# A change to a kernel

A Trainium2 kernel in raw Bass. Each change is traced through the code before it is run; then its result is given, and at the end why.

## The inputs

From the reference program:

~~~python
kernel_name = 'mk_early_fusion_d1_tok_img1024_r4_dc9029'
~~~

The reference program's inputs, by name, type and shape:

~~~text
x: float32 [32, 3, 96, 96]
txt: float32 [32, 77, 256]
L0_tok_Wp: float32 [768, 256]
L0_tok_bp: float32 [256]
L0_tok_ln1_g: float32 [768]
L0_tok_ln1_b: float32 [768]
L0_tok_ln2_g: float32 [256]
L0_tok_ln2_b: float32 [256]
L0_attn_Wq: float32 [256, 256]
L0_attn_Wk: float32 [256, 256]
L0_attn_Wv: float32 [256, 256]
L0_attn_Wproj: float32 [256, 256]
L0_attn_lq1: float32 [16]
L0_attn_lk1: float32 [16]
L0_attn_lq2: float32 [16]
L0_attn_lk2: float32 [16]
L0_ffn_w_gate: float32 [704, 256]
L0_ffn_w_up: float32 [704, 256]
L0_ffn_w_down: float32 [256, 704]
~~~

## The kernel

This version passes the check below. Parts that the changes do not touch are left out, as marked.

~~~python
import math
from contextlib import ExitStack
from functools import partial
import concourse.bass as bass
import numpy as np
from concourse import mybir
F32 = mybir.dt.float32
F32R = mybir.dt.float32r
I32 = mybir.dt.int32
ALU = mybir.AluOpType
ACT = mybir.ActivationFunctionType
AXX = mybir.AxisListType.X
P = 128
NSEQ, C_IN, HW, PATCH = 32, 3, 96, 16
SIDE = HW // PATCH
NIMG = SIDE * SIDE
NTXT = 77
T = NIMG + NTXT
D = 256
KD = D // P
PD = PATCH * PATCH * C_IN
KP = PD // P
NPATCH = NSEQ * NIMG
PT = NPATCH // P
ROWS = NSEQ * T
FT = (ROWS + P - 1) // P
LAST = ROWS - (FT - 1) * P
HX = D + 2
NH = 8
SH = 2 * NH
HD = D // SH
VD = D // NH
GS = 4
NG = SH // GS
CH = P // HD
INTER = 704
KI = (INTER + P - 1) // P
HALF = INTER // 2
BLK = 16
NB_X = D // BLK
NB_H = INTER // BLK
LN_EPS = 1e-5
RMS_EPS = float(np.finfo(np.float32).eps)
LAMBDA_INIT = 0.8 - 0.6 * math.exp(-0.3 * 4)
CODE = 2.0 ** -22
EXPONENT, HALF_BIT = 0x7F800000, 0x00400000
SHORT = 1.0 + 2.0 ** -21
MIN_SCALE = 1e-12
def after(engine, sem, value):
    if not (isinstance(value, int) and value <= 0):
        engine.wait_ge(sem, value)
def blocks(ap, n):
    return ap.rearrange("p (b e) -> p b e", e=n)
def spread(ap, n):
    return ap.unsqueeze(2).broadcast_to([ap.shape[0], ap.shape[1], n])
def pass_wait(engine, passed):
    engine.sem_inc(passed, 1)
def newton(dve, root_made, step, i, v, r, a, b, rs):
# ... lines 59 to 62 left out
    dve.wait_ge(step, 3 * i + 2)
    dve.scalar_tensor_tensor(rs, b, 1.5, r, ALU.add, ALU.mult).then_inc(step, 1)
    dve.wait_ge(step, 3 * i + 3)
def early_fusion(nc, patches, txt, wp, bp, g1, b1, g2, b2, wqkv_t, wproj_t, lambdas, wgu, wdown,
                 cos_sin, out):
    h_dram = nc.dram_tensor("h_dram", (NPATCH, D), F32).ap()
    h2_dram = nc.dram_tensor("h2_dram", (FT * P, HX), F32).ap()
    with ExitStack() as ctx:
        def local(stack, name, shape, dt=F32):
            return stack.enter_context(nc.sbuf_tensor(name, shape, dt))
        sb = partial(local, ctx)
        def sem(name):
            return ctx.enter_context(nc.semaphore(name))
        dve_passed, pool_passed = sem("dve_passed"), sem("pool_passed")
        bank4 = ctx.enter_context(nc.psum_tensor("bank4", [P, 4, 512], F32))
        bank2 = ctx.enter_context(nc.psum_tensor("bank2", [P, 2, 512], F32))
        bank_a = ctx.enter_context(nc.psum_tensor("bank_a", [P, 512], F32))
        bank_b = ctx.enter_context(nc.psum_tensor("bank_b", [P, 512], F32))
        ident = sb("ident", [P, P])
# ... lines 82 to 85 left out
        wd_hi, wd_lo = sb("wd_hi", [P, KI, D], F32R), sb("wd_lo", [P, KI, D], F32R)
        trig = sb("trig", [P, 2, HD])
        lam = sb("lam", [P, 1])
        def split3(pe, dst, a_hi, a_lo, w_hi, w_lo, chunks):
            passes = [(a, w, k) for k in range(chunks) for a, w in ((a_hi, w_hi), (a_hi, w_lo), (a_lo, w_hi))]
            for n, (a, w, k) in enumerate(passes):
                last = pe.matmul(dst, a(k), w(k), start=(n == 0), stop=(n == len(passes) - 1))
            return last
# ... lines 94 to 101 left out
        bias = sb("bias", [P, D])
# ... lines 103 to 111 left out
        NW = 11 * D + 2 * INTER
# ... lines 113 to 117 left out
        s_px, s_wp, s_small, s_raw, s_wf = sem("px_loaded"), sem("wp_loaded"), sem("small_loaded"), sem("raw_loaded"), sem("wf_loaded")
# ... lines 119 to 148 left out
            def _(sp):
                sp.dma_start(px[:], patches[0:P, :]).then_inc(s_px, 16)
                sp.dma_start(wp_sb[:], wp.rearrange("(k p) n -> p k n", p=P)).then_inc(s_wp, 16)
                for i, (g, dst) in enumerate(((g1, gb1[:, 0, :]), (b1, gb1[:, 1, :]))):
                    with nc.allow_non_contiguous_dma("a column of gains"):
                        sp.dma_start(dst, g.rearrange("(k p) -> p k", p=P)).then_inc(s_small, 16)
                sp.dma_start(bias[:], bp.partition_broadcast(P)).then_inc(s_small, 16)
                sp.dma_start(gb2[:, 0, :], g2.partition_broadcast(P)).then_inc(s_small, 16)
                sp.dma_start(gb2[:, 1, :], b2.partition_broadcast(P)).then_inc(s_small, 16)
                sp.dma_start(trig[0:T], cos_sin).then_inc(s_small, 16)
                for i, l in enumerate(lambdas):
                    sp.dma_start(lq[:, i, :], l.partition_broadcast(P)).then_inc(s_small, 16)
                sp.dma_start(wf[:, 0:11 * D].rearrange("p (j n) -> p j n", j=11),
                             wgu.rearrange("(j p) n -> p j n", p=P)).then_inc(s_wf, 16)
                sp.dma_start(wf[:, 11 * D:NW].rearrange("p (r n) -> p r n", r=KD),
                             wdown.rearrange("(r p) n -> p r n", p=P)).then_inc(s_wf, 16)
                sp.dma_start(wqkv_raw[:], wqkv_t.rearrange("(k p) n -> p k n", p=P)).then_inc(s_raw, 16)
                sp.dma_start(wproj_raw[:], wproj_t.rearrange("(k p) n -> p k n", p=P)).then_inc(s_raw, 16)
                sp.wait_ge(s_zero, 1)
                sp.dma_start(h2_dram[ROWS:FT * P, :], zrow[0:FT * P - ROWS, :]).then_inc(s_zpad, 16)
                with sp.Fori(1, PT) as i:
                    sp.wait_ge(s_pn, i)
                    sp.dma_start(px[:], patches[bass.ts(i, P), :]).then_inc(s_px, 16)
                    sp.wait_ge(s_y4, i)
                    sp.dma_start(h_dram[bass.ts(i - 1, P), :], y4[:]).then_inc(s_tst, 16)
                sp.wait_ge(s_y4, PT)
                sp.dma_start(h_dram[(PT - 1) * P:PT * P, :], y4[:]).then_inc(s_tst, 16)
                sp.wait_ge(s_tst, 16 * PT)
                sp.wait_ge(s_zpad, 16)
# ... lines 178 to 278 left out
            def _(act):
                act.preload_act_table_set("natural_log_exp_and_others")
                def root(v, log, r, s_v, s_log, s_r, i):
                    act.wait_ge(s_v, i + 1)
                    act.activation(log, v, ACT.Ln).then_inc(s_log, 1)
                    act.wait_ge(s_log, i + 1)
                    act.activation(r, log, ACT.Exp, scale=-0.5).then_inc(s_r, 1)
                def patch_root(i):
                    root(v1[:], r1[:], r1[:], s_v1, s_lnexp_a, s_r1, i)
                def patch_copy(i):
                    act.wait_ge(s_ptr, i + 1)
                    after(act, s_tok, i)
                    act.activation(p_t[:].rearrange("p (b k) n -> p b (k n)", b=2), bank2[:, :, 0:KP // 2 * P],
                                   ACT.Copy).then_inc(s_pev, 1)
                patch_root(0)
                patch_copy(0)
                with act.Fori(0, PT - 1) as i:
                    patch_root(i + 1)
                    root(v2[:], r2[:], r2[:], s_v2, s_lnexp_b, s_r2, i)
                    patch_copy(i + 1)
                root(v2[:], r2[:], r2[:], s_v2, s_lnexp_b, s_r2, PT - 1)
                act.wait_ge(s_lam, 3)
                act.activation(lexp[:], ldot[:], ACT.Exp).then_inc(s_lexp, 1)
                act.wait_ge(s_cen, 4)
                act.activation(wqkv_hi[:], wqkv_raw[:], ACT.Copy).then_inc(s_whi, 1)
                act.activation(wproj_hi[:], wproj_raw[:], ACT.Copy).then_inc(s_whi, 1)
                act.wait_ge(s_q, 5)
                act.activation(wf[:], wn, ACT.Copy, scale=CODE).then_inc(s_q_act, 1)
                for n, (srcs, dsts) in enumerate(wgroups):
                    act.wait_ge(s_wtr, n + 1)
                    for hi, lo, at, width, rows in dsts:
                        i = act.activation(hi, weight_ps[n % 2][0:rows, at:at + width], ACT.Copy)
                    i.then_inc(s_wev, 1)
            @block.gpsimd
            def _(pool):
                pool.memset(ident[:], 0.0).then_inc(s_ident, 1)
                pool.memset(head_rows[:], 1.0).then_inc(s_ident, 1)
                pool.wait_ge(s_ident, 2)
                pool.affine_select(out=ident[:], in_=ident[:], compare_op=ALU.not_equal, fill=1.0, base=0,
                                   pattern=[[-1, P]], channel_multiplier=1).then_inc(s_ident, 1)
                pool.affine_select(out=head_rows[:], in_=head_rows[:], compare_op=ALU.is_ge, fill=0.0, base=0,
                                   pattern=[[-HD, CH]], channel_multiplier=1).then_inc(s_ident, 1)
                pool.wait_ge(s_ident, 4)
                pool.affine_select(out=head_rows[:], in_=head_rows[:], compare_op=ALU.is_ge, fill=0.0, base=HD - 1,
                                   pattern=[[HD, CH]], channel_multiplier=-1).then_inc(s_ident, 1)
                pool.wait_ge(s_small, 16 * 10)
                def gain(i):
                    after(pool, s_y4, i)
                    pool.wait_ge(s_y2, i + 1)
                    pool.tensor_tensor(y3[:], y2[:], gb2[:, 0, :], ALU.mult).then_inc(s_y3, 1)
                    pool.wait_ge(s_y3, i + 1)
                    after(pool, s_tst, 16 * i)
                    pool.tensor_tensor(y4[:], y3[:], gb2[:, 1, :], ALU.add).then_inc(s_y4, 1)
                gain(0)
                with pool.Fori(1, PT) as i:
                    gain(i)
# ... lines 335 to 379 left out
        NV = 2 + NH + 2 * SH
        var, root, root_a, root_b, rstd = (sb(f"var_{i}", [P, NV]) for i in range(5))
        HEADS, QK = slice(2, 2 + NH), slice(2 + NH, NV)
        moments = sb("moments", [P, 2, 2])
# ... lines 384 to 392 left out
        h2 = sb("h2", [P, HX])
# ... lines 394 to 405 left out
        FIRST, LAST_STEP = -3, NSEQ + 2
        def pipeline(engine, steps):
            for b in range(FIRST, 4):
                steps(b)
# ... lines 410 to 413 left out
        def has_roots(b):
            return isinstance(b, int) is False or FIRST + 1 <= b <= LAST_STEP
        def has(b, lo, hi):
            return not isinstance(b, int) or lo <= b <= hi
        def seq(b, n):
            return has(b, -n, NSEQ - 1 - n)
        def xo_chunks(b):
            return slice(0 if seq(b, 2) else KD, 2 * KD if seq(b, -2) else KD)
        with nc.Block() as block:
            @block.sync
            def _(sp):
                def load_rows(dst, b, loaded):
                    sp.dma_start(dst[0:NIMG, :], h_dram[bass.ds(b * NIMG, NIMG), :]).then_inc(loaded, 16)
                    sp.dma_start(dst[NIMG:T, :], txt[bass.ds(b * NTXT, NTXT), :]).then_inc(loaded, 16)
                def steps(b):
                    if seq(b, -3):
                        sp.wait_ge(m["h2_ready"], b - 2)
                        sp.dma_start(h2_dram[bass.ds((b - 3) * T, T - 1), :], h2[0:T - 1, :]).then_inc(m["h2_stored"], 16)
                        sp.dma_start(h2_dram[bass.ds((b - 3) * T + T - 1, 1), :], h2[T - 1:T, :]).then_inc(m["h2_stored"], 16)
                    if seq(b, 3):
                        after(sp, m["ln_applied"], b + 3)
                        load_rows(hx, b + 3, m["hx_loaded"])
                    if seq(b, -1):
                        after(sp, m["h2_added"], b - 1)
                        load_rows(hr, b - 1, m["hr_loaded"])
                pipeline(sp, steps)
                sp.wait_ge(m["h2_stored"], 32 * NSEQ)
# ... lines 441 to 491 left out
                def steps(b):
                    if seq(b, 2) or seq(b, -2):
                        transposes(b)
                    if seq(b, 0):
                        scores(b, 0)
                        scores(b, 1)
                    if seq(b, 2):
                        qk(b)
                    if seq(b, -2):
                        project(b)
                    if seq(b, 0):
                        scores(b, 2)
                        scores(b, 3)
                    if seq(b, 1):
                        qk_transposes(b)
                    if seq(b, 0):
                        pv(b, 0)
                        pv(b, 1)
                    if seq(b, 2):
                        v(b)
                    if seq(b, 0):
                        pv(b, 2)
                        pv(b, 3)
                pipeline(pe, steps)
            @block.scalar
            def _(act):
# ... lines 518 to 551 left out
                def v_stage(b):
                    act.wait_ge(m["v_made"], b + 2)
                    after(act, m["v_moved"], b + 1)
                    act.activation(v_next[0:T, :], v_ps[0:T, :], ACT.Copy).then_inc(m["v_staged"], 1)
                def z_square(b):
                    act.wait_ge(m["mix_step"], 5 * b)
                    act.activation(z2[0:T, :], z[0:T, :], ACT.Square).then_inc(m["z_squared"], 1)
                def steps(b):
                    if seq(b, 2) or seq(b, -2):
                        xo_high(b)
                    if seq(b, 0):
                        exps(b, 0)
                    if seq(b, 1):
                        v_stage(b)
                    if seq(b, 0):
                        exps(b, 1)
                    if seq(b, 2):
                        squares(b)
                    if seq(b, -1):
                        z_square(b)
                    if seq(b, 0):
                        exps(b, 2)
                        exps(b, 3)
                    if seq(b, 1):
                        k_copy(b)
                    if has_roots(b + 1):
                        roots(b + 1)
                    if seq(b, 1):
                        q_blocks(b)
                pipeline(act, steps)
            @block.gpsimd
            def _(pool):
                sn = trig[0:T, 1, :].rearrange("p (two d) -> p two d", two=2)
                def join_moments(b):
                    pool.wait_ge(m["newton"], 3 * b + 9)
                    pass_wait(pool, pool_passed)
                    pool.tensor_copy(h2[0:T, D:D + 1], moments[0:T, 1, 0:1])
                    pool.tensor_copy(h2[0:T, D + 1:D + 2], rstd[0:T, 1:2]).then_inc(m["h2_ready"], 1)
                def sines(b):
                    pool.wait_ge(m["qk_scaled"], b + 2)
# ... lines 592 to 604 left out
                def v_move(b):
# ... lines 606 to 609 left out
                    pass_wait(pool, pool_passed)
                    pool.tensor_copy(v_sb[0:T, :, 0:VD], blocks(v_next[0:T, :], VD)).then_inc(m["v_moved"], 1)
                def steps(b):
                    if seq(b, -3):
                        join_moments(b)
                    if seq(b, 1):
                        sines(b)
                    if seq(b, 0):
                        for g in range(NG):
                            mask(b, g)
                    if seq(b, 1):
                        v_move(b)
# ... lines 622 to 636 left out
                def ln_apply(b):
                    dve.tensor_scalar(xn[0:T, :], hx[0:T, :], moments[0:T, 0, 0:1], rstd[0:T, 0:1], ALU.subtract,
                                      ALU.mult).then_inc(m["ln_applied"], 1)
# ... lines 640 to 712 left out
                def steps(b):
                    if has_roots(b):
                        newton_step(b)
                    if seq(b, 2):
                        ln_apply(b)
                    if seq(b, -2):
                        o_apply(b)
                    if seq(b, 1):
                        scale_qk(b)
                        cosines(b)
                    if seq(b, 2) or seq(b, -2):
                        xo_low(b)
                    if seq(b, -1):
                        mix(b)
                    if seq(b, 1):
                        rope_sum(b)
                    if seq(b, 3):
                        ln_sums(b)
                    if seq(b, -1):
                        z_sums(b)
                    if seq(b, -2):
                        residual(b)
                    if seq(b, 2):
                        qk_sums(b)
                    if seq(b, -2):
                        out_sums(b)
                    if seq(b, -1):
                        z_var(b)
                    if seq(b, 2):
                        qk_var(b)
                    if has(b, FIRST, LAST_STEP - 1):
                        variances(b)
# ... lines 745 to 748 left out
        xb, rb = sb("xb", [P, HX]), sb("rb", [P, D])
        xa, x_quot, x_exp, x_small, x_sum, x_code, x_deq = (sb(f"fx_{i}", [P, D]) for i in range(7))
        x_amax, x_short, x_scale, x_inv = (sb(f"fxb_{i}", [P, NB_X]) for i in range(4))
        fx_hi, fx_lo = sb("fx_hi", [P, KD, P], F32R), sb("fx_lo", [P, KD, P], F32R)
        gate, hid, h_quot, h_exp, h_small, h_sum, h_code = (sb(f"fh_{i}", [P, INTER]) for i in range(7))
        h_deq = sb("h_deq", [P, KI * P])
        h_amax, h_short, h_scale, h_inv = (sb(f"fhb_{i}", [P, NB_H]) for i in range(4))
        fh_hi, fh_lo = sb("fh_hi", [P, KI, P], F32R), sb("fh_lo", [P, KI, P], F32R)
        res = sb("res", [P, D])
        gate_ps = bank4[:, 0:2, 0:HALF]
        up_ps = bank4[:, 2:4, 0:HALF]
        down_ps = bank_a[:, 0:D]
        fxt_ps = bank_b[:, 0:KD * P]
        names = ("x_loaded r_loaded stored x_normed x_scales x_quot x_exp x_small x_sum x_coded x_deq xt_made "
                 "xt_high xt_low gate_made up_made silu_made hidden_made h_scales h_quot h_exp h_small h_sum h_coded "
                 "h_deq ht_made ht_high ht_low down_made out_made pad_zeroed")
        f = {n: sem("f_" + n) for n in names.split()}
        def ffn_pipeline(engine, steps):
            steps(-1)
            steps(0)
            with engine.Fori(1, FT - 1) as t:
                steps(t)
            steps(FT - 1)
            steps(FT)
        with nc.Block() as block:
            @block.sync
            def _(sp):
                def load(t):
                    after(sp, f["x_normed"], t)
                    sp.dma_start(xb[:], h2_dram[bass.ds(t * P, P), :]).then_inc(f["x_loaded"], 16)
                def load_residual(t):
                    after(sp, f["out_made"], t)
                    sp.dma_start(rb[:], h2_dram[bass.ds(t * P, P), 0:D]).then_inc(f["r_loaded"], 16)
                def store(t, rows):
                    sp.wait_ge(f["out_made"], t + 1)
                    sp.dma_start(out[bass.ds(t * P, rows), :], res[0:rows, :]).then_inc(f["stored"], 16)
                load(0)
                load(1)
                load_residual(0)
                load(2)
                with sp.Fori(3, FT) as t:
                    load(t)
                    store(t - 3, P)
                    load_residual(t - 2)
                for t in range(FT - 3, FT):
                    store(t, P if t < FT - 1 else LAST)
                    if t < FT - 1:
                        load_residual(t + 1)
                sp.wait_ge(f["stored"], 16 * FT)
            @block.vector
            def _(dve):
                dve.memset(h_deq[:, INTER:KI * P], 0.0).then_inc(f["pad_zeroed"], 1)
                def scales(i, src, amax, short, scale, inv, made, used):
                    dve.tensor_reduce(amax[:], blocks(src[:], BLK), AXX, ALU.max,
                                      apply_absolute_value=True).then_inc(f[made], 1)
                    dve.wait_ge(f[made], 4 * i + 1)
                    dve.tensor_scalar(short[:], amax[:], SHORT / 6.0, MIN_SCALE, ALU.mult, ALU.max).then_inc(f[made], 1)
                    after(dve, f[used], i)
                    dve.tensor_scalar(scale[:], amax[:], -1.0 / (6.0 * CODE), -MIN_SCALE / CODE,
                                      ALU.mult, ALU.min).then_inc(f[made], 1)
                    dve.wait_ge(f[made], 4 * i + 2)
                    dve.reciprocal(inv[:], short[:]).then_inc(f[made], 1)
                def codes(i, quot, exp, small, total, code, s_quot, s_exp, s_small, s_sum, s_coded, used):
                    dve.wait_ge(f[s_quot], i + 1)
                    dve.tensor_scalar(exp[:].bitcast(I32), quot[:].bitcast(I32), EXPONENT, HALF_BIT,
                                      ALU.bitwise_and, ALU.bitwise_or).then_inc(f[s_exp], 1)
                    dve.wait_ge(f[s_exp], i + 1)
                    dve.wait_ge(f[s_small], i + 1)
                    dve.scalar_tensor_tensor(total[:], exp[:], 1.5, small[:], ALU.max, ALU.add).then_inc(f[s_sum], 1)
                    dve.wait_ge(f[s_sum], i + 1)
                    after(dve, f[used], i)
                    dve.scalar_tensor_tensor(code[:], exp[:], 1.5, total[:], ALU.max,
                                             ALU.subtract).then_inc(f[s_coded], 1)
                def x_norm(t):
                    dve.wait_ge(f["x_loaded"], 16 * t + 16)
                    dve.tensor_scalar(xa[:], xb[:, 0:D], xb[:, D:D + 1], xb[:, D + 1:D + 2], ALU.subtract,
                                      ALU.mult).then_inc(f["x_normed"], 1)
                    dve.wait_ge(f["x_normed"], t + 1)
                    scales(t, xa, x_amax, x_short, x_scale, x_inv, "x_scales", "x_deq")
                    dve.wait_ge(f["x_scales"], 4 * t + 4)
                    dve.tensor_tensor(blocks(x_quot[:], BLK), blocks(xa[:], BLK), spread(x_inv[:], BLK),
                                      ALU.mult).then_inc(f["x_quot"], 1)
                    codes(t, x_quot, x_exp, x_small, x_sum, x_code, "x_quot", "x_exp", "x_small", "x_sum", "x_coded", "x_deq")
                def hidden(t):
                    dve.wait_ge(f["silu_made"], t + 1)
                    dve.wait_ge(f["up_made"], t + 1)
                    after(dve, f["h_quot"], t)
                    after(dve, f["h_scales"], 4 * t)
                    dve.tensor_tensor(hid[:].rearrange("p (a n) -> p a n", a=2), up_ps,
                                      gate[:].rearrange("p (a n) -> p a n", a=2), ALU.mult).then_inc(f["hidden_made"], 1)
                    dve.wait_ge(f["hidden_made"], t + 1)
                    scales(t, hid, h_amax, h_short, h_scale, h_inv, "h_scales", "h_deq")
                def h_low(t):
                    dve.wait_ge(f["ht_high"], t + 1)
                    dve.tensor_tensor(fh_lo[:].rearrange("p k n -> p (k n)"), bank2[:].rearrange("p a n -> p (a n)")[:, 0:KI * P],
                                      fh_hi[:].bitcast(F32).rearrange("p k n -> p (k n)"), ALU.subtract).then_inc(f["ht_low"], 1)
                def add_residual(t):
                    dve.wait_ge(f["down_made"], t + 1)
                    dve.wait_ge(f["r_loaded"], 16 * t + 16)
                    after(dve, f["stored"], 16 * t)
                    dve.tensor_tensor(res[:], down_ps, rb[:], ALU.add).then_inc(f["out_made"], 1)
                def x_low(t):
                    dve.wait_ge(f["xt_high"], t + 1)
                    dve.tensor_tensor(fx_lo[:].rearrange("p k n -> p (k n)"), fxt_ps,
                                      fx_hi[:].bitcast(F32).rearrange("p k n -> p (k n)"), ALU.subtract).then_inc(f["xt_low"], 1)
                def steps(t):
                    if has(t, -1, FT - 2):
                        x_norm(t + 1)
                    if has(t, 0, FT - 1):
                        hidden(t)
                    if has(t, 1, FT):
                        h_low(t - 1)
                    if has(t, 0, FT - 1):
                        codes(t, h_quot, h_exp, h_small, h_sum, h_code, "h_quot", "h_exp", "h_small", "h_sum", "h_coded", "h_deq")
                    if has(t, 1, FT):
                        add_residual(t - 1)
                    if has(t, -1, FT - 2):
                        x_low(t + 1)
                ffn_pipeline(dve, steps)
            @block.gpsimd
            def _(pool):
                def x_dequantise(t):
                    pool.wait_ge(f["x_coded"], t + 1)
                    after(pool, f["xt_made"], t)
                    pool.tensor_tensor(blocks(x_deq[:], BLK), blocks(x_code[:], BLK), spread(x_scale[:], BLK),
                                       ALU.mult).then_inc(f["x_deq"], 1)
                def h_quotient(t):
                    pool.wait_ge(f["h_scales"], 4 * t + 4)
                    after(pool, f["h_sum"], t)
                    pool.tensor_tensor(blocks(h_quot[:], BLK), blocks(hid[:], BLK), spread(h_inv[:], BLK),
                                       ALU.mult).then_inc(f["h_quot"], 1)
                def h_dequantise(t):
                    pool.wait_ge(f["h_coded"], t + 1)
                    after(pool, f["ht_made"], t)
                    pool.tensor_tensor(blocks(h_deq[:, 0:INTER], BLK), blocks(h_code[:], BLK), spread(h_scale[:], BLK),
                                       ALU.mult).then_inc(f["h_deq"], 1)
                def steps(t):
                    if has(t, -1, FT - 2):
                        x_dequantise(t + 1)
                    if has(t, 0, FT - 1):
                        h_quotient(t)
                        h_dequantise(t)
                ffn_pipeline(pool, steps)
            @block.scalar
            def _(act):
                act.preload_act_table(ACT.Silu)
                def x_shrink(t):
                    act.wait_ge(f["x_quot"], t + 1)
                    after(act, f["x_sum"], t)
                    act.activation(x_small[:], x_quot[:], ACT.Copy, scale=CODE).then_inc(f["x_small"], 1)
                def silu(t):
                    act.wait_ge(f["gate_made"], t + 1)
                    after(act, f["hidden_made"], t)
                    act.activation(gate[:].rearrange("p (a n) -> p a n", a=2), gate_ps, ACT.Silu).then_inc(f["silu_made"], 1)
                def h_high(t):
                    act.wait_ge(f["ht_made"], t + 1)
                    after(act, f["down_made"], t)
                    act.activation(fh_hi[:].rearrange("p k n -> p (k n)"), bank2[:].rearrange("p a n -> p (a n)")[:, 0:KI * P],
                                   ACT.Copy).then_inc(f["ht_high"], 1)
                def h_shrink(t):
                    act.wait_ge(f["h_quot"], t + 1)
                    after(act, f["h_sum"], t)
                    act.activation(h_small[:], h_quot[:], ACT.Copy, scale=CODE).then_inc(f["h_small"], 1)
                def x_high(t):
                    act.wait_ge(f["xt_made"], t + 1)
                    after(act, f["up_made"], t)
                    act.activation(fx_hi[:].rearrange("p k n -> p (k n)"), fxt_ps, ACT.Copy).then_inc(f["xt_high"], 1)
                def steps(t):
                    if has(t, -1, FT - 2):
                        x_shrink(t + 1)
                    if has(t, 0, FT - 1):
                        silu(t)
                    if has(t, 1, FT):
                        h_high(t - 1)
                    if has(t, 0, FT - 1):
                        h_shrink(t)
                    if has(t, -1, FT - 2):
                        x_high(t + 1)
                ffn_pipeline(act, steps)
            @block.tensor
            def _(pe):
                def gate_up(t):
                    pe.wait_ge(f["xt_low"], t + 1)
                    after(pe, f["silu_made"], t)
                    hi, lo = (lambda k: fx_hi[:, k, :]), (lambda k: fx_lo[:, k, :])
                    for n in range(4):
                        if n == 2:
                            after(pe, f["hidden_made"], t)
                        cols = slice(n * HALF, (n + 1) * HALF)
                        mm = split3(pe, bank4[:, n, 0:HALF], hi, lo, lambda k: wgu_hi[:, k, cols],
                                    lambda k: wgu_lo[:, k, cols], KD)
                        if n == 1:
                            mm.then_inc(f["gate_made"], 1)
                    mm.then_inc(f["up_made"], 1)
                def h_transposes(t):
                    pe.wait_ge(f["h_deq"], t + 1)
                    after(pe, f["ht_low"], t)
                    for k in range(KI):
                        mm = pe.transpose(bank2[:, k // 4, k % 4 * P:(k % 4 + 1) * P], h_deq[:, k * P:(k + 1) * P], ident[:])
                    mm.then_inc(f["ht_made"], 1)
                def down(t):
                    pe.wait_ge(f["ht_low"], t + 1)
                    after(pe, f["out_made"], t)
                    split3(pe, down_ps, lambda k: fh_hi[:, k, :], lambda k: fh_lo[:, k, :],
                           lambda k: wd_hi[:, k, :], lambda k: wd_lo[:, k, :], KI).then_inc(f["down_made"], 1)
                def x_transposes(t):
                    pe.wait_ge(f["x_deq"], t + 1)
                    after(pe, f["xt_low"], t)
                    for k in range(KD):
                        mm = pe.transpose(fxt_ps[:, k * P:(k + 1) * P], x_deq[:, k * P:(k + 1) * P], ident[:])
                    mm.then_inc(f["xt_made"], 1)
                def steps(t):
                    if has(t, 0, FT - 1):
                        gate_up(t)
                    if has(t, 1, FT):
                        h_transposes(t - 1)
                        down(t - 1)
                    if has(t, -1, FT - 2):
                        x_transposes(t + 1)
                pe.wait_ge(f["pad_zeroed"], 1)
                ffn_pipeline(pe, steps)
        part.close()
def kernel(x, txt, L0_tok_Wp, L0_tok_bp, L0_tok_ln1_g, L0_tok_ln1_b, L0_tok_ln2_g, L0_tok_ln2_b,
# ... lines 972 to 994 left out
    aps = {k: nc.dram_tensor("in_" + k, v.shape, mybir.dt.from_np(v.dtype), kind="ExternalInput").ap()
           for k, v in data.items()}
    out = nc.dram_tensor("out", (ROWS, D), F32, kind="ExternalOutput").ap()
# ... lines 998 to 1002 left out
~~~

## The check

Each version is built for the chip and then run in the instruction-level simulator with its race detector on. The run must end, and the outputs must be finite and agree with the reference within bounds. A version can fail by a data race, a semaphore race, a deadlock, NaN or inf, wrong values, a read of memory that it has not written, or a refusal by the build. The simulator fills memory that was never written with NaN and refuses most reads of bytes that still belong to an earlier tile.

## Change 1, to the kernel above

~~~diff
--- before.py
+++ after.py
@@ -86,10 +86,10 @@
         wd_hi, wd_lo = sb("wd_hi", [P, KI, D], F32R), sb("wd_lo", [P, KI, D], F32R)
         trig = sb("trig", [P, 2, HD])
         lam = sb("lam", [P, 1])
-        def split3(pe, dst, a_hi, a_lo, w_hi, w_lo, chunks):
+        def split3(pe, dst, a_hi, a_lo, w_hi, w_lo, chunks, start=True):
             passes = [(a, w, k) for k in range(chunks) for a, w in ((a_hi, w_hi), (a_hi, w_lo), (a_lo, w_hi))]
             for n, (a, w, k) in enumerate(passes):
-                last = pe.matmul(dst, a(k), w(k), start=(n == 0), stop=(n == len(passes) - 1))
+                last = pe.matmul(dst, a(k), w(k), start=(start and n == 0), stop=(n == len(passes) - 1))
             return last
         part = ExitStack()
         sb = partial(local, part)
@@ -412,7 +412,7 @@
             for b in range(NSEQ - 3, LAST_STEP + 1):
                 steps(b)
         def has_roots(b):
-            return isinstance(b, int) is False or FIRST + 1 <= b <= LAST_STEP
+            return has(b, FIRST + 1, LAST_STEP)
         def has(b, lo, hi):
             return not isinstance(b, int) or lo <= b <= hi
         def seq(b, n):
@@ -585,7 +585,7 @@
                 def join_moments(b):
                     pool.wait_ge(m["newton"], 3 * b + 9)
                     pass_wait(pool, pool_passed)
-                    pool.tensor_copy(h2[0:T, D:D + 1], moments[0:T, 1, 0:1])
+                    pool.tensor_scalar(h2[0:T, D:D + 1], moments[0:T, 1, 0:1], rstd[0:T, 1:2], -1.0, ALU.mult, ALU.mult)
                     pool.tensor_copy(h2[0:T, D + 1:D + 2], rstd[0:T, 1:2]).then_inc(m["h2_ready"], 1)
                 def sines(b):
                     pool.wait_ge(m["qk_scaled"], b + 2)
@@ -759,212 +759,231 @@
         up_ps = bank4[:, 2:4, 0:HALF]
         down_ps = bank_a[:, 0:D]
         fxt_ps = bank_b[:, 0:KD * P]
-        names = ("x_loaded r_loaded stored x_normed x_scales x_quot x_exp x_small x_sum x_coded x_deq xt_made "
-                 "xt_high xt_low gate_made up_made silu_made hidden_made h_scales h_quot h_exp h_small h_sum h_coded "
-                 "h_deq ht_made ht_high ht_low down_made out_made pad_zeroed")
+        ht_ps = bank2[:].rearrange("p a n -> p (a n)")[:, 0:KI * P]
+        names = ("x_loaded r_loaded stored x_normed x_amax x_short x_scaled x_inv x_quot x_exp x_small x_sum x_coded x_deq xt_made "
+                 "xt_high xt_low gate_made up_made silu_made hidden_made h_amax h_short h_scaled h_inv h_quot h_exp h_small h_sum "
+                 "h_coded h_deq ht_made ht_high ht_low down_made out_made pad_zeroed")
         f = {n: sem("f_" + n) for n in names.split()}
         def ffn_pipeline(engine, steps):
-            steps(-1)
-            steps(0)
-            with engine.Fori(1, FT - 1) as t:
+            for t in range(-2, 3):
                 steps(t)
-            steps(FT - 1)
-            steps(FT)
+            with engine.Fori(3, FT - 2) as t:
+                steps(t)
+            for t in range(FT - 2, FT + 2):
+                steps(t)
+        def tile(t, n):
+            return has(t, -n, FT - 1 - n)
         with nc.Block() as block:
             @block.sync
             def _(sp):
                 def load(t):
-                    after(sp, f["x_normed"], t)
-                    sp.dma_start(xb[:], h2_dram[bass.ds(t * P, P), :]).then_inc(f["x_loaded"], 16)
+                    after(sp, f["x_normed"], t + 2)
+                    sp.dma_start(xb[:], h2_dram[bass.ds((t + 2) * P, P), :]).then_inc(f["x_loaded"], 16)
                 def load_residual(t):
-                    after(sp, f["out_made"], t)
-                    sp.dma_start(rb[:], h2_dram[bass.ds(t * P, P), 0:D]).then_inc(f["r_loaded"], 16)
-                def store(t, rows):
-                    sp.wait_ge(f["out_made"], t + 1)
-                    sp.dma_start(out[bass.ds(t * P, rows), :], res[0:rows, :]).then_inc(f["stored"], 16)
-                load(0)
-                load(1)
-                load_residual(0)
-                load(2)
-                with sp.Fori(3, FT) as t:
-                    load(t)
-                    store(t - 3, P)
-                    load_residual(t - 2)
-                for t in range(FT - 3, FT):
-                    store(t, P if t < FT - 1 else LAST)
-                    if t < FT - 1:
-                        load_residual(t + 1)
+                    after(sp, f["down_made"], t - 1)
+                    sp.dma_start(rb[:], h2_dram[bass.ds((t - 1) * P, P), 0:D]).then_inc(f["r_loaded"], 16)
+                def store(t):
+                    rows = LAST if isinstance(t, int) and t - 2 == FT - 1 else P
+                    sp.wait_ge(f["out_made"], t - 1)
+                    sp.dma_start(out[bass.ds((t - 2) * P, rows), :], res[0:rows, :]).then_inc(f["stored"], 16)
+                def steps(t):
+                    if tile(t, 2):
+                        load(t)
+                    if tile(t, -1):
+                        load_residual(t)
+                    if tile(t, -2):
+                        store(t)
+                ffn_pipeline(sp, steps)
                 sp.wait_ge(f["stored"], 16 * FT)
             @block.vector
             def _(dve):
                 dve.memset(h_deq[:, INTER:KI * P], 0.0).then_inc(f["pad_zeroed"], 1)
-                def scales(i, src, amax, short, scale, inv, made, used):
-                    dve.tensor_reduce(amax[:], blocks(src[:], BLK), AXX, ALU.max,
+                def amax(src, dst, made):
+                    dve.tensor_reduce(dst[:], blocks(src[:], BLK), AXX, ALU.max,
                                       apply_absolute_value=True).then_inc(f[made], 1)
-                    dve.wait_ge(f[made], 4 * i + 1)
-                    dve.tensor_scalar(short[:], amax[:], SHORT / 6.0, MIN_SCALE, ALU.mult, ALU.max).then_inc(f[made], 1)
-                    after(dve, f[used], i)
-                    dve.tensor_scalar(scale[:], amax[:], -1.0 / (6.0 * CODE), -MIN_SCALE / CODE,
+                def short(amax_of, dst, made):
+                    dve.tensor_scalar(dst[:], amax_of[:], SHORT / 6.0, MIN_SCALE, ALU.mult, ALU.max).then_inc(f[made], 1)
+                def scale(amax_of, dst, made):
+                    dve.tensor_scalar(dst[:], amax_of[:], -1.0 / (6.0 * CODE), -MIN_SCALE / CODE,
                                       ALU.mult, ALU.min).then_inc(f[made], 1)
-                    dve.wait_ge(f[made], 4 * i + 2)
-                    dve.reciprocal(inv[:], short[:]).then_inc(f[made], 1)
-                def codes(i, quot, exp, small, total, code, s_quot, s_exp, s_small, s_sum, s_coded, used):
-                    dve.wait_ge(f[s_quot], i + 1)
+                def exponent(quot, exp, made):
                     dve.tensor_scalar(exp[:].bitcast(I32), quot[:].bitcast(I32), EXPONENT, HALF_BIT,
-                                      ALU.bitwise_and, ALU.bitwise_or).then_inc(f[s_exp], 1)
-                    dve.wait_ge(f[s_exp], i + 1)
-                    dve.wait_ge(f[s_small], i + 1)
-                    dve.scalar_tensor_tensor(total[:], exp[:], 1.5, small[:], ALU.max, ALU.add).then_inc(f[s_sum], 1)
-                    dve.wait_ge(f[s_sum], i + 1)
-                    after(dve, f[used], i)
-                    dve.scalar_tensor_tensor(code[:], exp[:], 1.5, total[:], ALU.max,
-                                             ALU.subtract).then_inc(f[s_coded], 1)
-                def x_norm(t):
-                    dve.wait_ge(f["x_loaded"], 16 * t + 16)
-                    dve.tensor_scalar(xa[:], xb[:, 0:D], xb[:, D:D + 1], xb[:, D + 1:D + 2], ALU.subtract,
-                                      ALU.mult).then_inc(f["x_normed"], 1)
-                    dve.wait_ge(f["x_normed"], t + 1)
-                    scales(t, xa, x_amax, x_short, x_scale, x_inv, "x_scales", "x_deq")
-                    dve.wait_ge(f["x_scales"], 4 * t + 4)
+                                      ALU.bitwise_and, ALU.bitwise_or).then_inc(f[made], 1)
+                def rounded(exp, small, total, made):
+                    dve.scalar_tensor_tensor(total[:], exp[:], 1.5, small[:], ALU.max, ALU.add).then_inc(f[made], 1)
+                def codes(exp, total, code, made):
+                    dve.scalar_tensor_tensor(code[:], exp[:], 1.5, total[:], ALU.max, ALU.subtract).then_inc(f[made], 1)
+                def x_maxima(t):
+                    dve.wait_ge(f["x_normed"], t + 3)
+                    amax(xa, x_amax, "x_amax")
+                    dve.wait_ge(f["x_amax"], t + 3)
+                    short(x_amax, x_short, "x_short")
+                    after(dve, f["x_deq"], t + 2)
+                    scale(x_amax, x_scale, "x_scaled")
+                    dve.wait_ge(f["x_short"], t + 3)
+                    dve.reciprocal(x_inv[:], x_short[:]).then_inc(f["x_inv"], 1)
+                def x_quotient(t):
+                    dve.wait_ge(f["x_inv"], t + 3)
                     dve.tensor_tensor(blocks(x_quot[:], BLK), blocks(xa[:], BLK), spread(x_inv[:], BLK),
                                       ALU.mult).then_inc(f["x_quot"], 1)
-                    codes(t, x_quot, x_exp, x_small, x_sum, x_code, "x_quot", "x_exp", "x_small", "x_sum", "x_coded", "x_deq")
+                def x_exponent(t):
+                    dve.wait_ge(f["x_quot"], t + 3)
+                    exponent(x_quot, x_exp, "x_exp")
+                def x_round(t):
+                    dve.wait_ge(f["x_exp"], t + 3)
+                    dve.wait_ge(f["x_small"], t + 3)
+                    rounded(x_exp, x_small, x_sum, "x_sum")
+                def x_codes(t):
+                    dve.wait_ge(f["x_sum"], t + 3)
+                    codes(x_exp, x_sum, x_code, "x_coded")
+                def x_low(t):
+                    dve.wait_ge(f["xt_high"], t + 2)
+                    dve.tensor_tensor(fx_lo[:].rearrange("p k n -> p (k n)"), fxt_ps,
+                                      fx_hi[:].bitcast(F32).rearrange("p k n -> p (k n)"), ALU.subtract).then_inc(f["xt_low"], 1)
                 def hidden(t):
                     dve.wait_ge(f["silu_made"], t + 1)
                     dve.wait_ge(f["up_made"], t + 1)
                     after(dve, f["h_quot"], t)
-                    after(dve, f["h_scales"], 4 * t)
                     dve.tensor_tensor(hid[:].rearrange("p (a n) -> p a n", a=2), up_ps,
                                       gate[:].rearrange("p (a n) -> p a n", a=2), ALU.mult).then_inc(f["hidden_made"], 1)
+                def h_maxima(t):
                     dve.wait_ge(f["hidden_made"], t + 1)
-                    scales(t, hid, h_amax, h_short, h_scale, h_inv, "h_scales", "h_deq")
+                    after(dve, f["h_scaled"], t)
+                    amax(hid, h_amax, "h_amax")
+                def h_inverse(t):
+                    dve.wait_ge(f["h_amax"], t + 1)
+                    short(h_amax, h_short, "h_short")
+                    dve.wait_ge(f["h_short"], t + 1)
+                    dve.reciprocal(h_inv[:], h_short[:]).then_inc(f["h_inv"], 1)
+                def h_exponent(t):
+                    dve.wait_ge(f["h_quot"], t)
+                    exponent(h_quot, h_exp, "h_exp")
+                def h_scales(t):
+                    after(dve, f["h_deq"], t - 1)
+                    scale(h_amax, h_scale, "h_scaled")
+                def h_round(t):
+                    dve.wait_ge(f["h_exp"], t)
+                    dve.wait_ge(f["h_small"], t)
+                    rounded(h_exp, h_small, h_sum, "h_sum")
+                def h_codes(t):
+                    dve.wait_ge(f["h_sum"], t)
+                    codes(h_exp, h_sum, h_code, "h_coded")
                 def h_low(t):
-                    dve.wait_ge(f["ht_high"], t + 1)
-                    dve.tensor_tensor(fh_lo[:].rearrange("p k n -> p (k n)"), bank2[:].rearrange("p a n -> p (a n)")[:, 0:KI * P],
+                    dve.wait_ge(f["ht_high"], t - 1)
+                    dve.tensor_tensor(fh_lo[:].rearrange("p k n -> p (k n)"), ht_ps,
                                       fh_hi[:].bitcast(F32).rearrange("p k n -> p (k n)"), ALU.subtract).then_inc(f["ht_low"], 1)
-                def add_residual(t):
-                    dve.wait_ge(f["down_made"], t + 1)
-                    dve.wait_ge(f["r_loaded"], 16 * t + 16)
-                    after(dve, f["stored"], 16 * t)
-                    dve.tensor_tensor(res[:], down_ps, rb[:], ALU.add).then_inc(f["out_made"], 1)
-                def x_low(t):
-                    dve.wait_ge(f["xt_high"], t + 1)
-                    dve.tensor_tensor(fx_lo[:].rearrange("p k n -> p (k n)"), fxt_ps,
-                                      fx_hi[:].bitcast(F32).rearrange("p k n -> p (k n)"), ALU.subtract).then_inc(f["xt_low"], 1)
                 def steps(t):
-                    if has(t, -1, FT - 2):
-                        x_norm(t + 1)
-                    if has(t, 0, FT - 1):
-                        hidden(t)
-                    if has(t, 1, FT):
-                        h_low(t - 1)
-                    if has(t, 0, FT - 1):
-                        codes(t, h_quot, h_exp, h_small, h_sum, h_code, "h_quot", "h_exp", "h_small", "h_sum", "h_coded", "h_deq")
-                    if has(t, 1, FT):
-                        add_residual(t - 1)
-                    if has(t, -1, FT - 2):
-                        x_low(t + 1)
+                    for n, do in ((2, x_maxima), (2, x_quotient), (2, x_exponent), (-2, h_low), (2, x_round),
+                                  (-1, h_exponent), (2, x_codes), (0, hidden), (-1, h_round), (-1, h_scales),
+                                  (0, h_maxima), (1, x_low), (-1, h_codes), (0, h_inverse)):
+                        if tile(t, n):
+                            do(t)
                 ffn_pipeline(dve, steps)
             @block.gpsimd
             def _(pool):
                 def x_dequantise(t):
-                    pool.wait_ge(f["x_coded"], t + 1)
-                    after(pool, f["xt_made"], t)
+                    pool.wait_ge(f["x_coded"], t + 2)
+                    after(pool, f["xt_made"], t + 1)
                     pool.tensor_tensor(blocks(x_deq[:], BLK), blocks(x_code[:], BLK), spread(x_scale[:], BLK),
                                        ALU.mult).then_inc(f["x_deq"], 1)
+                def h_dequantise(t):
+                    pool.wait_ge(f["h_coded"], t - 1)
+                    after(pool, f["ht_made"], t - 2)
+                    pool.tensor_tensor(blocks(h_deq[:, 0:INTER], BLK), blocks(h_code[:], BLK), spread(h_scale[:], BLK),
+                                       ALU.mult).then_inc(f["h_deq"], 1)
                 def h_quotient(t):
-                    pool.wait_ge(f["h_scales"], 4 * t + 4)
-                    after(pool, f["h_sum"], t)
+                    pool.wait_ge(f["h_inv"], t)
+                    after(pool, f["h_sum"], t - 1)
                     pool.tensor_tensor(blocks(h_quot[:], BLK), blocks(hid[:], BLK), spread(h_inv[:], BLK),
                                        ALU.mult).then_inc(f["h_quot"], 1)
-                def h_dequantise(t):
-                    pool.wait_ge(f["h_coded"], t + 1)
-                    after(pool, f["ht_made"], t)
-                    pool.tensor_tensor(blocks(h_deq[:, 0:INTER], BLK), blocks(h_code[:], BLK), spread(h_scale[:], BLK),
-                                       ALU.mult).then_inc(f["h_deq"], 1)
                 def steps(t):
-                    if has(t, -1, FT - 2):
-                        x_dequantise(t + 1)
-                    if has(t, 0, FT - 1):
-                        h_quotient(t)
-                        h_dequantise(t)
+                    for n, do in ((-2, h_dequantise), (1, x_dequantise), (-1, h_quotient)):
+                        if tile(t, n):
+                            do(t)
                 ffn_pipeline(pool, steps)
             @block.scalar
             def _(act):
                 act.preload_act_table(ACT.Silu)
+                def x_norm(t):
+                    act.wait_ge(f["x_loaded"], 16 * t + 48)
+                    after(act, f["x_quot"], t + 2)
+                    act.activation(xa[:], xb[:, 0:D], ACT.Identity, bias=xb[:, D:D + 1],
+                                   scale=xb[:, D + 1:D + 2]).then_inc(f["x_normed"], 1)
                 def x_shrink(t):
-                    act.wait_ge(f["x_quot"], t + 1)
-                    after(act, f["x_sum"], t)
+                    act.wait_ge(f["x_quot"], t + 3)
+                    after(act, f["x_sum"], t + 2)
                     act.activation(x_small[:], x_quot[:], ACT.Copy, scale=CODE).then_inc(f["x_small"], 1)
                 def silu(t):
                     act.wait_ge(f["gate_made"], t + 1)
                     after(act, f["hidden_made"], t)
                     act.activation(gate[:].rearrange("p (a n) -> p a n", a=2), gate_ps, ACT.Silu).then_inc(f["silu_made"], 1)
                 def h_high(t):
-                    act.wait_ge(f["ht_made"], t + 1)
-                    after(act, f["down_made"], t)
-                    act.activation(fh_hi[:].rearrange("p k n -> p (k n)"), bank2[:].rearrange("p a n -> p (a n)")[:, 0:KI * P],
-                                   ACT.Copy).then_inc(f["ht_high"], 1)
+                    act.wait_ge(f["ht_made"], t - 1)
+                    after(act, f["down_made"], t - 2)
+                    act.activation(fh_hi[:].rearrange("p k n -> p (k n)"), ht_ps, ACT.Copy).then_inc(f["ht_high"], 1)
                 def h_shrink(t):
-                    act.wait_ge(f["h_quot"], t + 1)
-                    after(act, f["h_sum"], t)
+                    act.wait_ge(f["h_quot"], t)
+                    after(act, f["h_sum"], t - 1)
                     act.activation(h_small[:], h_quot[:], ACT.Copy, scale=CODE).then_inc(f["h_small"], 1)
                 def x_high(t):
-                    act.wait_ge(f["xt_made"], t + 1)
-                    after(act, f["up_made"], t)
+                    act.wait_ge(f["xt_made"], t + 2)
+                    after(act, f["up_made"], t + 1)
                     act.activation(fx_hi[:].rearrange("p k n -> p (k n)"), fxt_ps, ACT.Copy).then_inc(f["xt_high"], 1)
+                def rows_out(t):
+                    act.wait_ge(f["down_made"], t - 1)
+                    after(act, f["stored"], 16 * t - 32)
+                    act.activation(res[:], down_ps, ACT.Copy).then_inc(f["out_made"], 1)
                 def steps(t):
-                    if has(t, -1, FT - 2):
-                        x_shrink(t + 1)
-                    if has(t, 0, FT - 1):
-                        silu(t)
-                    if has(t, 1, FT):
-                        h_high(t - 1)
-                    if has(t, 0, FT - 1):
-                        h_shrink(t)
-                    if has(t, -1, FT - 2):
-                        x_high(t + 1)
+                    for n, do in ((2, x_shrink), (0, silu), (-2, h_high), (-1, h_shrink), (1, x_high), (-2, rows_out)):
+                        if n == 2 and tile(t, 2):
+                            x_norm(t)
+                        if tile(t, n):
+                            do(t)
                 ffn_pipeline(act, steps)
             @block.tensor
             def _(pe):
-                def gate_up(t):
-                    pe.wait_ge(f["xt_low"], t + 1)
-                    after(pe, f["silu_made"], t)
+                def gate_up(t, half):
+                    if half == 0:
+                        pe.wait_ge(f["xt_low"], t + 1)
+                        after(pe, f["silu_made"], t)
+                    else:
+                        after(pe, f["hidden_made"], t)
                     hi, lo = (lambda k: fx_hi[:, k, :]), (lambda k: fx_lo[:, k, :])
-                    for n in range(4):
-                        if n == 2:
-                            after(pe, f["hidden_made"], t)
+                    for n in (2 * half, 2 * half + 1):
                         cols = slice(n * HALF, (n + 1) * HALF)
                         mm = split3(pe, bank4[:, n, 0:HALF], hi, lo, lambda k: wgu_hi[:, k, cols],
                                     lambda k: wgu_lo[:, k, cols], KD)
-                        if n == 1:
-                            mm.then_inc(f["gate_made"], 1)
-                    mm.then_inc(f["up_made"], 1)
+                    mm.then_inc(f[("gate_made", "up_made")[half]], 1)
                 def h_transposes(t):
-                    pe.wait_ge(f["h_deq"], t + 1)
-                    after(pe, f["ht_low"], t)
+                    pe.wait_ge(f["h_deq"], t - 1)
+                    after(pe, f["ht_low"], t - 2)
                     for k in range(KI):
                         mm = pe.transpose(bank2[:, k // 4, k % 4 * P:(k % 4 + 1) * P], h_deq[:, k * P:(k + 1) * P], ident[:])
                     mm.then_inc(f["ht_made"], 1)
                 def down(t):
-                    pe.wait_ge(f["ht_low"], t + 1)
-                    after(pe, f["out_made"], t)
+                    pe.wait_ge(f["r_loaded"], 16 * t - 16)
+                    after(pe, f["out_made"], t - 2)
+                    pe.matmul(down_ps, ident[:], rb[:], start=True, stop=False)
+                    pe.wait_ge(f["ht_low"], t - 1)
                     split3(pe, down_ps, lambda k: fh_hi[:, k, :], lambda k: fh_lo[:, k, :],
-                           lambda k: wd_hi[:, k, :], lambda k: wd_lo[:, k, :], KI).then_inc(f["down_made"], 1)
+                           lambda k: wd_hi[:, k, :], lambda k: wd_lo[:, k, :], KI, start=False).then_inc(f["down_made"], 1)
                 def x_transposes(t):
-                    pe.wait_ge(f["x_deq"], t + 1)
-                    after(pe, f["xt_low"], t)
+                    pe.wait_ge(f["x_deq"], t + 2)
+                    after(pe, f["xt_low"], t + 1)
                     for k in range(KD):
                         mm = pe.transpose(fxt_ps[:, k * P:(k + 1) * P], x_deq[:, k * P:(k + 1) * P], ident[:])
                     mm.then_inc(f["xt_made"], 1)
                 def steps(t):
-                    if has(t, 0, FT - 1):
-                        gate_up(t)
-                    if has(t, 1, FT):
-                        h_transposes(t - 1)
-                        down(t - 1)
-                    if has(t, -1, FT - 2):
-                        x_transposes(t + 1)
+                    if tile(t, 0):
+                        gate_up(t, 0)
+                    if tile(t, -2):
+                        h_transposes(t)
+                    if tile(t, 0):
+                        gate_up(t, 1)
+                    if tile(t, 1):
+                        x_transposes(t)
+                    if tile(t, -2):
+                        down(t)
                 pe.wait_ge(f["pad_zeroed"], 1)
                 ffn_pipeline(pe, steps)
         part.close()
~~~

### Trace

1. Hunks in order.
- `split3` gains `start=True`; the first matmul uses `start=(start and n == 0)`.
- `has_roots` is rewritten through `has`.
- `join_moments` writes `h2[:, D]` on Pool as `moments*rstd*-1` instead of a copy.
- FFN names: `x_scales`/`h_scales` split into amax, short, scaled and inv semaphores (six more in all); `ht_ps` names the `bank2` view.
- `ffn_pipeline` runs -2..2, a loop 3..26, then 27..30; `tile(t, n)` guards.
- SP: `load`, `load_residual` and `store` become steps.
- DVE: stages are split and reordered; `x_norm` and `add_residual` leave it.
- Pool: three stages reordered.
- ACT: gains `x_norm` (`xb` to `xa`) and `rows_out` (`down_ps` to `res`).
- PE: `gate_up` halved; `down` opens with an `ident` by `rb` matmul into `bank_a`.

2. Constants: T = 36 + 77 = 113, ROWS = 3616, FT = 29, LAST = 32. `tile(t, n)` holds for -n <= t <= 28-n. n=2 covers -2..26 and n=-2 covers 2..30. Inside the loop `has` returns true for every n; t=3..26 lies within both extremes and all those between. Every stage runs 29 times.

3. `has_roots`: `has` returns true for a register and the same range for an int. It is defined later in the text but before any call. Equal behaviour.

4. `join_moments`: is the new value what its reader needs? `x_norm` on ACT computes `rstd*x + bias` with `bias=xb[:, D:D+1]` = -mean*rstd, which is (x-mean)*rstd. The only printed reader of column D is that one. The Pool operands are SBUF, and `rstd` was already read by the second instruction, whose `h2_ready` increment follows the new one. The Pool instruction reads and writes the same partitions, so no cross-core read appears. The lines that overwrite `rstd` and `moments` are left out; the `newton` wait and the `h2_ready` increment stay in place. The padding rows hold zeros in all HX columns, so tile 28 yields 0*0+0.

5. Is Identity with pointer bias and scale legal after the Silu preload? The Trainium skill's ScalarE page says scale and bias may be `[128,1]` pointers and that the cheap functions, identity among them, are in every set. Legal.

6. `xb`: `load(t)` waits `x_normed >= t+2`, so tile t+1 has been read before tile t+2 overwrites it. ACT waits `16*t + 48`: 16 at t=-2, 48 at t=0, 464 = 16*29 at t=26. No later load can fill the count early, because it waits for `x_normed`.

7. `xa`: ACT waits `x_quot >= t+2` before overwriting. The quotient waited `x_inv`, whose reciprocal waited `x_short`, itself after `x_amax`. Both readers are done.

8. DVE read-after-write on one engine needs waits: the DVE page says its drain does not make that safe. `short` and `scale` come after the `x_amax` wait; reciprocal waits `x_short`; quotient `x_inv`; exponent `x_quot`; round `x_exp` and `x_small`; codes `x_sum`. On the h side: `hidden_made`, `h_amax`, `h_short`, `h_quot`, `h_exp`, `h_small`, `h_sum`. All present.

9. Can the next `amax` overwrite `x_amax` while `scale` reads it, there being no `x_scaled` wait? `x_maxima(t)` waits `x_normed t+3`, which ACT gave after `x_quot t+2`, which followed `x_inv t+2`, a reciprocal behind that scale on the strict FIFO DVE queue. The DVE page's pipeline flush between operations supports that order. There is more: the same DVE had by then also waited `x_quot`, `x_exp` and `x_sum`. On the h side `scale` sits right before `h_maxima`, and there `after(dve, f["h_scaled"], t)` closes it: t=1 waits 1, t=28 waits 28.

10. Pool reads `x_scale` after only `x_coded`. The scale precedes the codes by four DVE instructions with waits on the later ones, including `x_inv`; the write is done. `h_scale` for tile t-1 is written before `x_low`, `h_codes`; in step t the intervening `h_maxima` waited `h_scaled t`. When t=29, `h_maxima` and `x_low` are absent and `h_scales` is followed directly by `h_codes`; FIFO and the flush then order the completion behind `h_coded` 29, as a later instruction's increment covers an earlier one in `join_moments`.

11. Overwrites on the x side. `x_scale`, `x_code`, `x_exp`, `x_sum`: `after(dve, f["x_deq"], t + 2)` precedes them, and Pool waited `x_coded t+2`. `x_quot`: the previous `x_round` waited `x_small t+2`. `x_small`: ACT waits `x_sum t+2`. `x_inv`: the previous exponent waited `x_quot`.

12. Overwrites on the h side. `hid`: `after h_quot t`, and that quotient waited `h_inv t`, past the maxima. `h_exp` and `h_sum`: `h_quot t` comes from Pool after `h_dequantise(t)` waited `h_coded t-1`; t=29 has that stage too (tile 27). `h_code` and `h_scale`: `h_scales` waits `h_deq t-1`. `h_quot` and `h_small`: `h_sum t-1`. `h_inv`: `hidden` waited `h_quot t`. `h_deq`: `ht_made t-2`.

13. PSUM. `bank4` 0:2 is rewritten after `silu_made t`, 2:4 after `hidden_made t`. `bank2` is rewritten after `ht_low t-2`; 768 columns span two banks, each transpose inside one. `bank_b` after `xt_low t+1`, and DVE reads it after `xt_high`. `bank_a` after `out_made t-2`, where ACT is now its reader. `fx_hi` waits `up_made t+1`; `fh_hi` waits `down_made t-2`; each low half follows its high half.

14. `down`: the first matmul has `start=True`, the rest false, all on `bank_a` columns 0:256, with no other PE write between them. The PSUM page's rule of one `first_mm` per group holds. ident.T @ `rb` gives `rb`; both are fp32 SBUF operands. The Trainium skill does not say that an fp32 matmul and F32R ones cannot share a group; PSUM accumulates in fp32. This remains the least supported point.

15. `rb`: `load_residual` waits `down_made t-1` before tile t-1; `down(t)` waits `16*t - 16`: 16 at t=2, 464 at t=30. `res`: `after stored 16*t - 32` is skipped at t=2, 448 at t=30; `store` waits `out_made t-1`, and t=30 gives 28 = FT-1 so 32 rows.

16. Deadlock? At a middle step, t=10: SP loads tile 12 once ACT step 9 normed 12 tiles; ACT norms; DVE maxima needs `x_deq` 12, from Pool step 10 on DVE step 9's codes and PE step 9's transposes. DVE quotient frees `x_shrink`; `silu` needs only PE's first half; `h_high` needs `h_transposes`, which needs Pool's `h_deq` 9; `h_low` follows. Then `x_round`, `h_exponent` (Pool's quotient needs `h_inv` 10 from DVE step 9), `hidden` after PE's second half, `h_round` after `h_shrink`. `x_high` needs `x_transposes`; `x_low` follows; `down` needs `ht_low` 9; `rows_out` follows, then SP's residual and store. No edge points back. Steps -2 and 30 only lose stages.

17. Values: the affine form rounds slightly differently before quantisation, and the residual enters the sum first; both are fp32-size changes, and the first could flip a rare code.

18. Six extra semaphores stay a small growth; the total cannot be formed. The riskiest access is the `rb` matmul into `bank_a`, closed by the `r_loaded` and `out_made` waits. The forecast is a pass.

Verdict before the run: it passes the check (chance of passing: 83 in 100).

### Result

The version passed the check.

## Why change 1 passed

A near version failed with a data race:

~~~text
RaceCondition: Single-core race (core 0)
WRITE(fhb_0) without proper synchronization with prior op READ(fhb_0) which is DVE instruction #1053, but this WRITE is only synchronized with DVE instructions through #1051.
Prior Instruction I-2538 : DVE TensorScalarPtr out=[dt.float32@fhb_2_set:[[44, 128], [1, 44]]] in=[dt.float32@fhb_0_set:[[44, 128], [1, 44]], -699050.6666666666, -0.000004194304] op0=AluOpType.mult reverse0=False op1=AluOpType.min reverse1=False apply_transpose=False is_tensor_scalar_addr=False is_scalar_tensor_tensor=False is_tensor_tensor_scan=False negate_second_output=False  update:S[f_h_scaled]++1
[cut]
~~~

From that version to this one:

~~~diff
--- before.py
+++ after.py
@@ -849,4 +849,5 @@
                 def h_maxima(t):
                     dve.wait_ge(f["hidden_made"], t + 1)
+                    after(dve, f["h_scaled"], t)
                     amax(hid, h_amax, "h_amax")
                 def h_inverse(t):
~~~

The tightest place is `h_amax`. The DVE order puts `h_scales`, which reads `h_amax`, directly before `h_maxima`, which overwrites it with the next tile's maxima. The line `after(dve, f["h_scaled"], t)` holds the write until that read has completed: at t=1 it waits for 1, at t=28 for 28.

The near version lacks only that line. Its message names the read: the TensorScalarPtr from `fhb_0` (`h_amax`) into `fhb_2` (`h_scale`), DVE #1053, updating `f_h_scaled`. The write to `fhb_0`, whose instruction the excerpt does not print, is likely the `tensor_reduce` in `h_maxima`. "Only synchronized with DVE instructions through #1051" fits the wait left there: `hidden`, `h_round`, `h_scales` run in that order, so `hidden_made` likely covers #1051 and not #1053.

The deciding rule comes from the message: a DVE write after a DVE read needs a completion wait that reaches the read, or an explicit drain; queue order is not accepted. The DVE page describes a flush between operations, but adds that a next op which is not held starts earlier; its measured warning is about read-after-write, so it does not settle a write after a read. In the earlier kernel `hidden` carried `after(dve, f["h_scales"], 4 * t)`, which did the same job. Whether a chip would go wrong without the wait was not run.

The trace in hindsight. The forecast was right. Step 9 decided it: it names the back-to-back pair and the `h_scaled` line, with its values 1 and 28.

Its x-side argument holds under this checker too. The message counts DVE instructions "through #1051", so a wait on a later DVE instruction covers those before it, and the wait on `x_inv`, whose reciprocal follows the scale, reaches that read. What the message refuses is queue order with no such wait. The weak part is the appeal to the page's flush, since the page does not promise it for an op that is not held.

Step 10's "precedes the codes by four DVE instructions" is off: four stand between on the x side alone, and in a middle step `h_low` and `h_exponent` make six.

The pass settles step 14's doubt for the build and the simulator only, on fp32 and F32R in one group, and step 17's on rounding. Step 4 partly rested on left-out lines. Step 18 ranked the `rb` matmul riskiest, not `h_amax`.

To carry over. When a fused stage is split and reordered on the Vector engine, check that every write over a buffer has a semaphore wait reaching that buffer's last reader on the same engine, or an explicit drain, particularly where reader and writer become neighbours.
